# A change to a kernel

A Trainium2 kernel in raw Bass. Each change is traced through the code before it is run; then its result is given, and at the end why.

## The inputs

From the reference program:

~~~python
kernel_name = 'mk_lm_tower_d2_tok_ids256_r4_342f4c'
~~~

The reference program's inputs, by name, type and shape:

~~~text
x: int32 [32, 256]
L0_tok_W: float32 [50257, 64]
L0_attn_ln_g: float32 [64]
L0_attn_ln_b: float32 [64]
L0_attn_Wp: float32 [64, 64]
L0_attn_bp: float32 [64]
L0_attn_Wcf: float32 [64, 64]
L0_attn_bcf: float32 [64]
L0_attn_Wcb: float32 [64, 64]
L0_attn_bcb: float32 [64]
L0_attn_Wdbc_f: float32 [64, 48]
L0_attn_Wdt_f: float32 [16, 64]
L0_attn_bdt_f: float32 [64]
L0_attn_Alog_f: float32 [64, 16]
L0_attn_D_f: float32 [64]
L0_attn_Wdbc_b: float32 [64, 48]
L0_attn_Wdt_b: float32 [16, 64]
L0_attn_bdt_b: float32 [64]
L0_attn_Alog_b: float32 [64, 16]
L0_attn_D_b: float32 [64]
L0_ffn_router_w: float32 [8, 64]
L0_ffn_w1: float32 [8, 64, 64]
L0_ffn_b1: float32 [8, 64]
L0_ffn_w2: float32 [8, 64, 64]
L0_ffn_b2: float32 [8, 64]
L1_attn_ln_gamma: float32 [64]
L1_attn_ln_beta: float32 [64]
L1_attn_W_qkv: float32 [768, 64]
L1_attn_W_gate: float32 [256, 64]
L1_attn_b_gate: float32 [256]
L1_attn_W_final: float32 [64, 256]
L1_attn_b_final: float32 [64]
L1_ffn_weight: float32 [1, 8, 64, 64]
L1_ffn_proj_w: float32 [8, 64]
L1_ffn_proj_b: float32 [8]
L1_ffn_scale: float32 [1, 1, 64]
~~~

## The kernel

This version passes the check below. Parts that the changes do not touch are left out, as marked.

~~~python
from contextlib import ExitStack
import concourse.bass as bass
from concourse import mybir
F32 = mybir.dt.float32
BF16 = mybir.dt.bfloat16
I32 = mybir.dt.int32
U16 = mybir.dt.uint16
ALU = mybir.AluOpType
ACT = mybir.ActivationFunctionType
AX = mybir.AxisListType
P = 128
D = 64
SEQ = 256
BATCH = 32
GROUPS = 8
N = 512
TILES = 8
STATES = 16
DT_RANK = 16
EXPERTS = 8
HEADS = 8
HEAD_DIM = 32
EPS = 1e-5
STATE0, STATE_DT = 44, 2.5
ATT0, ATT_DT = 2, 1.7
ATT1 = ATT0 + ATT_DT * 34
BIN0, BIN_DT = ATT1 + 8, 0.7
PREP0 = 58
TAIL0 = 126
END = BIN0 + 15 + BIN_DT * (D + 2) + 1
SOFTPLUS_CAP = 40.0
RING = 3
RING_S = 4
_WIDTHS = [
# ... lines 35 to 45 left out
NCONST = _at
class Signal:
    def __init__(self, sem, per, seed=0):
        self.sem, self.per, self.seed = sem, per, seed
    def __call__(self, g, k):
        return self.sem, g * self.per + (k + self.seed)
def weave(*stages):
    at = [(next(s), i) for i, s in enumerate(stages)]
    while at:
        slot, i = min(at)
        at.remove((slot, i))
        following = next(stages[i], None)
        if following is not None:
            at.append((max(following, slot), i))
def iterations(fori, scan, experts, attention):
    weave(scan(0))
    weave(scan(1), experts(0))
    with fori(2, GROUPS) as i:
        weave(scan(i), experts(i - 1), attention(i - 2))
    weave(experts(GROUPS - 1), attention(GROUPS - 2))
    weave(attention(GROUPS - 1))
def not_first(g):
    return not isinstance(g, int) or g > 0
def bcast(ap, n):
    p, m = ap.shape
    return ap.unsqueeze(2).to_broadcast([p, m, n])
def build_tower(nc, table, ids, consts, selectors, ones_sel, w_exp, out):
    with ExitStack() as ctx:
        def sb(name, shape, dt=F32):
            return ctx.enter_context(nc.sbuf_tensor(name, shape, dt))
        signals = {}
        def sig(name, per, seed=0):
            s = Signal(ctx.enter_context(nc.semaphore(name)), per, seed)
            signals[name] = s
            return s
        cst = sb("cst", [P, NCONST])
        def C(name, i=0, w=None, rows=P):
            at, width = COL[name]
            w = width if w is None else w
            return cst[0:rows, at + i * w:at + (i + 1) * w]
# ... lines 86 to 89 left out
        idx_all = sb("idx_all", [P, (GROUPS + 1) * TILES], I32)
        idx = sb("idx", [P, TILES], I32)
        negA = sb("negA", [P, 2 * STATES])
        Wdt = sb("Wdt", [P, 2, P])
        half_bg = sb("half_bg", [P, 2])
        half_Wf = sb("half_Wf", [P, 2, D])
        emb = sb("emb", [P, N])
        hM = sb("hM", [P, N])
        hB = sb("hB", [P, N])
        stM = sb("stM", [P, 8, TILES])
        z1 = sb("z1", [P, N])
        um = sb("um", [P, 2, N])
        u = sb("u", [P, 2, N])
        r1 = um[0:96, :, :].rearrange("p j n -> p (j n)")
        SX = sb("SX", [96, 2, 2 * N], BF16)
# ... lines 105 to 108 left out
        hs = sb("hs", [P, 2, N])
        hi, mid = (bx[0:96, j, :].bitcast(BF16) for j in range(2))
        pC = sb("pC", [P, RING, N])
        xnF = pC[:, 0, :]
        xcM, sqM = pC[:, 1, :], pC[:, 2, :]
        xlM, xnM = sqM, xcM
        acc = sb("acc", [P, 2, N])
        th, sy, mF = pC, bx, hs[:, 0, :]
        hR = sb("hR", [P, N])
        xcR, sqR = sb("xcR", [P, N]), sb("sqR", [P, N])
        xR, xnR = sqR, xcR
        stR = sb("stR", [P, 8, TILES])
        aF = sb("aF", [P, N])
        nF = sb("nF", [P, N])
        rt = sb("rt", [P, 7, TILES * EXPERTS])
        rs8 = sb("rs8", [P, 9, TILES])
        comb = sb("comb", [P, TILES * EXPERTS])
        cT = nF[0:16, :]
# ... lines 127 to 138 left out
        nmx = sb("nmx", [P, RING_S, 2])
        rsum = sb("rsum", [P, RING_S, 2])
        rinv = sb("rinv", [P, RING_S, 2])
        prob = sb("prob", [P, RING_S, 2, SEQ])
        vs = sb("vs", [P, RING_S, 2, HEAD_DIM])
        xb = xcS[:, 0:N // 2].bitcast(BF16)
        G = xcS[0:96, N // 2:N].bitcast(BF16)
        sg = prob[:, :, 0, :].bitcast(BF16)
        outT = hS
        banks = [ctx.enter_context(nc.psum_tensor(f"ps{i}", [P, N], F32)) for i in range(8)]
        mb, eb, bb = ([b[:, :] for b in x] for x in (banks[0:2], banks[2:4], banks[4:8]))
        loaded = sig("loaded", 0)
        prepared = sig("prepared", 0)
        emb_landed = sig("emb_landed", 16 * TILES)
        idx_copied = sig("idx_copied", 1)
        emb_used = sig("emb_used", 1)
        chain_m, chain_e, chain_s = sig("chain_m", 3), sig("chain_e", 24), sig("chain_s", 2)
        ln_xc = [sig(f"ln_xc{i}", 1) for i in range(4)]
        ln_sq = [sig(f"ln_sq{i}", 1) for i in range(4)]
        ln_var = [sig(f"ln_var{i}", 1) for i in range(4)]
        ln_rs = [sig(f"ln_rs{i}", 6 if i in (0, 2) else 2) for i in range(4)]
        xl_ready = sig("xl_ready", 1)
        xn_ready = sig("xn_ready", 1)
        hM_ready = sig("hM_ready", 1)
        xnT_ready = sig("xnT_ready", 1)
        xnF_ready = sig("xnF_ready", 1)
        z1p_ready = sig("z1p_ready", 1)
        z1_ready = sig("z1_ready", 1)
        upre_ready = sig("upre_ready", 2)
# ... lines 168 to 192 left out
        h1_ready = sig("h1_ready", 1)
# ... lines 194 to 240 left out
        hR_done = sig("hR_done", 1)
        out_ready = sig("out_ready", 1)
        stored = sig("stored", 16, seed=16)
        LOADS = 5
        PREP_V = 3 + 3 + 8 * 6 + 1
        PREPARED = 1 + 1 + PREP_V
        block = ctx.enter_context(nc.Block())
        @block.sync
        def _(sp):
            sp.dma_start(idx_all[:, :], ids).then_inc(loaded.sem, 16)
            sp.dma_start(cst[:, :], consts).then_inc(loaded.sem, 16)
            sp.dma_start(sel[:, :, :].bitcast(U16), selectors).then_inc(loaded.sem, 16)
            sp.dma_start(ones_w[:, :, :].bitcast(U16), ones_sel).then_inc(loaded.sem, 16)
            sp.dma_start(kz[0:96, 0:8, :], w_exp).then_inc(loaded.sem, 16)
            sp.sem_inc(stored.sem, 16)
            def scan(g):
                yield 0
            def experts(g):
                yield 80
                for i in range(4):
                    sp.wait_ge(*pjA_done(g, 4 + i + 1))
                    if not_first(g):
                        sp.wait_ge(*sc_ready(g - 1, 32))
                    for r in range(4):
                        rows = slice(32 * r, 32 * r + 32)
                        sp.dma_start(kz[rows, 4 * i + r, :], kF[rows, i, :]).then_inc(kz_landed.sem, 16)
            def attention(g):
                yield END + 3
                sp.wait_ge(*out_ready(g, 1))
                start = g * P
                sp.dma_start(out[bass.ds(start, P), :], outT[:, :]).then_inc(stored.sem, 16)
            iterations(sp.Fori, scan, experts, attention)
            sp.wait_ge(*stored(GROUPS, 0))
            sp.wait_ge(*emb_landed(GROUPS + 1, 0))
        @block.gpsimd
        def _(pool):
            def gather(k):
                pool.indirect_dma_start(emb[:, k * D:(k + 1) * D], None, table,
                                        bass.IndirectOffsetOnAxis(ap=idx[:, k:k + 1], axis=0)
                                        ).then_inc(emb_landed.sem, 16)
            def root(g, i, st):
                var, rs, t, v2, r2 = (st[:, j, :] for j in range(1, 6))
                done = ln_rs[i]
                pool.wait_ge(*ln_var[i](g, 1))
                pool.tensor_tensor(t, var, C("eps64"), ALU.add).then_inc(done.sem, 1)
                pool.wait_ge(*done(g, 1))
                pool.tensor_tensor(rs, t, C("mhalf"), ALU.pow).then_inc(done.sem, 1)
                if done.per == 6:
                    pool.wait_ge(*done(g, 2))
                    pool.tensor_tensor(t, rs, rs, ALU.mult).then_inc(done.sem, 1)
                    pool.wait_ge(*done(g, 3))
                    pool.tensor_tensor(v2, t, var, ALU.mult).then_inc(done.sem, 1)
                    pool.wait_ge(*done(g, 4))
                    pool.tensor_tensor(v2, v2, C("eps"), ALU.add).then_inc(done.sem, 1)
                    pool.wait_ge(*done(g, 5))
                    pool.tensor_tensor(r2, v2, C("mhalf"), ALU.pow).then_inc(done.sem, 1)
            def normalise_again(g, i, xn, x, st):
                def tiles(ap):
                    return ap.rearrange("p (k d) -> p k d", k=TILES)
                pool.wait_ge(*ln_rs[i](g, 6))
                return pool.tensor_tensor(tiles(xn), tiles(x), bcast(st[:, 5, :], D), ALU.mult)
            pool.wait_ge(loaded.sem, 16 * LOADS)
            pool.tensor_copy(idx[:, :], idx_all[:, 0:TILES]).then_inc(idx_copied.sem, 1)
            pool.wait_ge(idx_copied.sem, 1)
            for k in range(TILES):
                gather(k)
            def scan(g):
                yield 0
                pool.wait_ge(*emb_landed(g, 16 * TILES))
                pool.wait_ge(*emb_used(g, 1))
                pool.tensor_copy(idx[:, :], idx_all[:, bass.ds(g * TILES + TILES, TILES)]).then_inc(idx_copied.sem, 1)
                yield 4.5
                pool.wait_ge(*idx_copied(g, 2))
                root(g, 0, stM)
                yield 8
                pool.wait_ge(*xl_ready(g, 1))
                normalise_again(g, 0, xnM, xlM, stM).then_inc(xn_ready.sem, 1)
                yield 10
                pool.tensor_tensor(hM[:, :], hM[:, :], xlM, ALU.add).then_inc(hM_ready.sem, 1)
                for k in range(TILES):
                    yield 14 + 3 * k
                    gather(k)
                yield STATE0 + 4
                pool.wait_ge(*delta_ready(g, 2))
                pool.tensor_tensor(du[:, 1, :], delta[:, 1, :], u[:, 1, :], ALU.mult).then_inc(du_b_ready.sem, 1)
                for d in range(2):
                    for n in range(STATES):
                        k = d * STATES + n
                        yield STATE0 + STATE_DT * k + 2.5
                        if n == 0:
                            pool.wait_ge(*acc_init(g, d + 1))
                        pool.wait_ge(*p_done(g, k + 1))
                        if n:
                            pool.wait_ge(*acc_done(g, k))
                        pool.tensor_tensor(acc[:, d, :], acc[:, d, :], pC[:, k % RING, :], ALU.add
                                           ).then_inc(acc_done.sem, 1)
            def experts(g):
                yield 4.5
                root(g, 1, stR)
                yield 10
                pool.wait_ge(*xm_ready(g, 1))
                pool.tensor_tensor(hR[:, :], hR[:, :], xR[:, :], ALU.add).then_inc(hm_ready.sem, 1)
                yield PREP0 + 4
                root(g, 2, stR)
                yield PREP0 + 8
                pool.wait_ge(*xa_ready(g, 1))
                normalise_again(g, 2, xnR[:, :], xR[:, :], stR).then_inc(xaa_ready.sem, 1)
                yield PREP0 + 9
                pool.tensor_tensor(hR[:, :], hR[:, :], xR[:, :], ALU.add).then_inc(hR_done.sem, 1)
            def attention(g):
                yield 0
                pool.wait_ge(*pjV_done(g, 4))
                for w in range(32):
                    sb_, a, r = w // 8, w // 4 % 2, w % 4
                    s, b = divmod(sb_, 2)
                    h = 4 * b + r
                    yield ATT0 + ATT_DT * w + 3.2
                    pool.wait_ge(*exp_done(g, 2 * w + 2))
                    if w >= RING_S:
                        pool.wait_ge(*ot_done(g, w - RING_S + 1))
                    pool.tensor_tensor(rinv[:, w % RING_S, :], rsum[:, w % RING_S, :], C("mone"), ALU.pow
                                       ).then_inc(rinv_ready.sem, 1)
                    pool.wait_ge(*rinv_ready(g, w + 1))
                    v = vT[:, 2 * s + a, :].rearrange("p (c m) -> p c m", c=2)[:, :, h * HEAD_DIM:(h + 1) * HEAD_DIM]
                    pool.tensor_tensor(vs[:, w % RING_S, :, :], v, bcast(rinv[:, w % RING_S, :], HEAD_DIM), ALU.mult
                                       ).then_inc(vs_ready.sem, 1)
                yield BIN0 + 4
                root(g, 3, stS)
            iterations(pool.Fori, scan, experts, attention)
        @block.tensor
        def _(pe):
            def flip(dst, src):
                for k in range(4):
                    i = pe.transpose(dst[:, k * P:(k + 1) * P], src[:, k * P:(k + 1) * P], ident)
                return i
            def mm(dst, lhsT, rhs, start=True, stop=True):
                return pe.matmul(dst, lhsT, rhs, start=start, stop=stop)
            def scan(g):
                yield 13.5
                pe.wait_ge(*xn_ready(g, 1))
                flip(mb[0], xnM).then_inc(xnT_ready.sem, 1)
                yield 16.5
                pe.wait_ge(*xnF_ready(g, 1))
                mm(mb[1], C("Wp"), xnF).then_inc(z1p_ready.sem, 1)
                for d in range(2):
                    yield 19 + d
                    if d == 0:
                        pe.wait_ge(*z1_ready(g, 1))
                    mm(mb[d], C("Wc", d, 128), z1[:, :]).then_inc(upre_ready.sem, 1)
                for d in range(2):
                    yield 27 + 5 * d
                    if d:
                        pe.wait_ge(*r1_ready(g, 1))
                    else:
                        pe.wait_ge(*u_ready(g, 2))
                    for j in range(2):
                        i = mm(mb[j][0:96, :], C("Wx", 2 * d + j, 96), u[:, d, :])
                    i.then_inc(xp_ready.sem, 1)
                for d in range(2):
                    yield 36.5 + d
                    pe.wait_ge(*r1_ready(g, 2))
                    mm(mb[d], Wdt[:, d, :], u[:, d, :]).then_inc(dpre_ready.sem, 1)
                for k in range(2 * STATES):
                    d, n = divmod(k, STATES)
                    yield STATE0 + STATE_DT * k - (1.7 if k else 1)
                    if k == 0:
                        pe.wait_ge(*delta_ready(g, 2))
                    else:
                        pe.wait_ge(*bx_done(g, k))
                    if n == 0:
                        pe.wait_ge(*sx_ready(g, d + 1))
                    mm(mb[0], sel[:, n, :], SX[:, d, 0:N]).then_inc(b_ready.sem, 1)
                    yield STATE0 + STATE_DT * k
                    if k:
                        pe.wait_ge(*p_done(g, k))
                    mm(mb[1], sel[:, n, :], SX[:, d, N:2 * N]).then_inc(c_ready.sem, 1)
                yield TAIL0 + 3
                pe.wait_ge(*m_ready(g, 1))
                flip(mb[0], mF).then_inc(mT_ready.sem, 1)
            def experts(g):
                def hidden(v):
                    if v == 1:
                        pe.wait_ge(*ls_ready(g, 1))
                    if v >= 2:
                        pe.wait_ge(*ge_ready(g, v - 1))
                    mm(eb[v % 2], C("W1", v, 128), aF[:, :]).then_inc(hp_ready.sem, 1)
                def spread(v):
                    ep, s = divmod(v, 2)
# ... lines 429 to 500 left out
            def attention(g):
# ... lines 502 to 543 left out
                pe.wait_ge(*xfF_ready(g, 2))
                mm(bb[1][0:96, :], C("proj"), aS[:, :]).then_inc(gp_ready.sem, 1)
                def expand(w):
                    if w >= 3:
                        pe.wait_ge(*sg_ready(g, w - 2))
                    o = 16 * (w % 4) + w // 4
                    mm(bb[w % 3], Wt[:, o, :], G).then_inc(w_ready.sem, 1)
                def reduce(w):
                    q, j = w % 4, w // 4
# ... lines 553 to 569 left out
            mm(mb[0][:, 0:P], C("dt_in", 0, 128, 32), C("dt_out", 0, 128, 32))
            mm(mb[1][:, 0:P], C("dt_in_b", 0, 128, 32), C("dt_out", 1, 128, 32)).then_inc(prepared.sem, 1)
            pe.wait_ge(prepared.sem, PREPARED)
            iterations(pe.Fori, scan, experts, attention)
        @block.scalar
        def _(act):
            def square(g, i, dst, src):
                act.wait_ge(*ln_xc[i](g, 1))
                act.activation(dst, src, ACT.Square).then_inc(ln_sq[i].sem, 1)
            def softplus_log(g, i):
                act.wait_ge(*um_ready(g, i + 1))
                act.activation(um[:, i % 2, :], um[:, i % 2, :], ACT.Exp).then_inc(se_ready.sem, 1)
                act.wait_ge(*se_ready(g, i + 1))
                act.activation(um[:, i % 2, :], um[:, i % 2, :], ACT.Ln, bias=1.0).then_inc(sl_ready.sem, 1)
            def scan(g):
                yield 0
                act.preload_act_table_set("natural_log_exp_and_others")
                yield 2.5
                square(g, 0, sqM, xcM)
                yield 15
                act.wait_ge(*xnT_ready(g, 1))
                act.activation(xnF, mb[0], ACT.Identity, bias=C("ln_b"), scale=C("ln_g")
                               ).then_inc(xnF_ready.sem, 1)
                yield 18
                act.wait_ge(*z1p_ready(g, 1))
                act.activation(z1[:, :], mb[1], ACT.Identity, bias=C("bp")).then_inc(z1_ready.sem, 1)
                for d in range(2):
                    yield 22.5 + 1.5 * d
                    softplus_log(g, d)
                for d in range(2):
                    yield 28.5 + 5 * d
                    act.wait_ge(*xp_ready(g, d + 1))
                    for j in range(2):
                        i = act.activation(hi[:, j * N:(j + 1) * N], mb[j][0:96, :], ACT.Copy)
                    i.then_inc(hi_ready.sem, 1)
                    yield 31.5 + 5 * d
                    act.wait_ge(*r1_ready(g, d + 1))
                    act.activation(mid, r1, ACT.Copy).then_inc(mid_ready.sem, 1)
                for d in range(2):
                    yield 39 + 1.5 * d
                    softplus_log(g, 2 + d)
                for k in range(2 * STATES):
                    d, n = divmod(k, STATES)
                    yield STATE0 + STATE_DT * k - 2
                    if n == 0:
                        act.wait_ge(*delta_ready(g, d + 1))
                    if n >= RING:
                        act.wait_ge(*h_done(g, k - RING + 1))
                    cols = slice(1, SEQ) if d == 0 else slice(0, SEQ - 1)
                    src = delta[:, d, :].rearrange("p (a t) -> p a t", a=2)[:, :, cols]
                    dst = dA[:, d, n % RING, :].rearrange("p (a t) -> p a t", a=2)[:, :, cols]
                    act.activation(dst, src, ACT.Exp, scale=negA[:, k:k + 1]).then_inc(dA_ready.sem, 1)
                yield TAIL0
                act.wait_ge(*acc_done(g, 2 * STATES))
                for d, src in enumerate((acc[:, 0, :], acc[:, 1, :], z1[:, :])):
                    act.activation(th[:, d, :], src, ACT.Tanh, scale=0.5).then_inc(th_ready.sem, 1)
            def experts(g):
                yield 2.5
                square(g, 1, sqR[:, :], xcR[:, :])
                yield 10.5
                act.wait_ge(*xmT_ready(g, 1))
                act.activation(aF[:, :], eb[0], ACT.Copy).then_inc(xmF_ready.sem, 1)
                def hidden():
                    for v in range(8):
# ... lines 634 to 645 left out
                act.wait_ge(*mo_mm(g, 8))
                act.activation(aF[:, :], eb[1], ACT.Copy).then_inc(moF_ready.sem, 1)
                yield PREP0 + 2
                square(g, 2, sqR[:, :], xcR[:, :])
                yield PREP0 + 9.5
                act.wait_ge(*xaT_ready(g, 1))
                act.activation(aF[:, :], eb[0], ACT.Copy).then_inc(xaF_ready.sem, 1)
                yield PREP0 + 14.5
                act.wait_ge(*xaT_ready(g, 2))
# ... lines 655 to 672 left out
            def attention(g):
                for w in range(32):
                    yield ATT0 + ATT_DT * w + 2
                    act.wait_ge(*nmx_ready(g, w + 1))
                    if w >= RING_S:
                        act.wait_ge(*ot_done(g, w - RING_S + 1))
                    for c in range(2):
                        act.activation(prob[:, w % RING_S, c, :], bb[w % 3][:, c * SEQ:(c + 1) * SEQ], ACT.Exp,
                                       bias=nmx[:, w % RING_S, c:c + 1], accum_out=rsum[:, w % RING_S, c:c + 1]
                                       ).then_inc(exp_done.sem, 1)
                yield ATT1 + 4
                act.wait_ge(*fo_ready(g, 1))
                act.activation(aS[:, :], bb[0], ACT.Identity, bias=C("bf")).then_inc(foF_ready.sem, 1)
                yield BIN0 + 2
                square(g, 3, sqS[:, :], xcS[:, :])
                yield BIN0 + 10.5
                act.wait_ge(*xfT_ready(g, 1))
                act.activation(aS[:, :], bb[0], ACT.Copy).then_inc(xfF_ready.sem, 1)
                act.activation(xb, bb[0], ACT.Sign).then_inc(xfF_ready.sem, 1)
                for w in range(D):
                    yield BIN0 + 15.5 + BIN_DT * w
                    act.wait_ge(*w_ready(g, w + 1))
                    if w >= RING_S:
                        act.wait_ge(*red_done(g, w - RING_S + 1))
                    act.activation(sg[:, w % RING_S, :], bb[w % 3], ACT.Sign).then_inc(sg_ready.sem, 1)
                yield END
                act.wait_ge(*red_done(g, D))
                act.activation(aS[:, :], bb[3], ACT.Identity, bias=0.0, scale=C("scale")).then_inc(yF_ready.sem, 1)
            act.wait_ge(loaded.sem, 16 * LOADS)
            act.activation(negA[:, :], C("Alog"), ACT.Exp).then_inc(prepared.sem, 1)
            act.wait_ge(prepared.sem, PREPARED)
            iterations(act.Fori, scan, experts, attention)
        @block.vector
        def _(dve):
            tt, ts, stt, red = dve.tensor_tensor, dve.tensor_scalar, dve.scalar_tensor_tensor, dve.tensor_reduce
            steps = {}
            def link(chain, g, ins):
                steps[chain] = steps.get(chain, 0) % chain.per + 1
                ins.then_inc(chain.sem, 1)
                dve.wait_ge(*chain(g, steps[chain]))
            def tiles(ap):
                return ap.rearrange("p (k d) -> p k d", k=TILES)
            def centre(chain, g, i, h, xc, st):
                link(chain, g, red(st[:, 0, :], tiles(h), AX.X, ALU.add))
                stt(tiles(xc), bcast(st[:, 0, :], D), -1.0 / D, tiles(h), ALU.mult, ALU.add).then_inc(ln_xc[i].sem, 1)
            def square_sum(g, i, sq, st):
                dve.wait_ge(*ln_sq[i](g, 1))
                red(st[:, 1, :], tiles(sq), AX.X, ALU.add).then_inc(ln_var[i].sem, 1)
            def normalise(g, i, x, xc, st):
                dve.wait_ge(*ln_rs[i](g, 2))
                return stt(tiles(x), tiles(xc), float(D) ** 0.5, bcast(st[:, 2, :], D), ALU.mult, ALU.mult)
            def clip(g, i, x, src, bias):
                ts(x, src, bias, None, ALU.add).then_inc(lin_ready.sem, 1)
                dve.wait_ge(*lin_ready(g, i + 1))
                ts(um[:, i % 2, :], x, SOFTPLUS_CAP, None, ALU.min).then_inc(um_ready.sem, 1)
            def softplus(g, i, x):
                dve.wait_ge(*sl_ready(g, i + 1))
                return tt(x, x, um[:, i % 2, :], ALU.max)
            def scan(g):
                def weigh_b(k):
                    d = k // STATES
                    dve.wait_ge(*b_ready(g, k + 1))
                    dve.wait_ge(*(du_b_ready if d else du_f_ready)(g, 1))
                    tt(bx[:, k % 2, :], du[:, d, :], mb[0], ALU.mult).then_inc(bx_done.sem, 1)
                yield 0
                dve.wait_ge(*emb_landed(g, 16 * TILES))
                if not_first(g):
                    dve.wait_ge(*h1_ready(g - 1, 1))
                tt(hM[:, :], emb[:, :], C("pe"), ALU.add).then_inc(emb_used.sem, 1)
                yield 1
                dve.wait_ge(*emb_used(g, 1))
                centre(chain_m, g, 0, hM[:, :], xcM, stM)
                yield 4
                square_sum(g, 0, sqM, stM)
                yield 7
                normalise(g, 0, xlM, xcM, stM).then_inc(xl_ready.sem, 1)
                for d in range(2):
                    yield 21 + 1.5 * d
                    dve.wait_ge(*upre_ready(g, d + 1))
                    clip(g, d, u[:, d, :], mb[d], C("bc", d, 1))
                for d in range(2):
                    yield 24.5 + 1.5 * d
                    softplus(g, d, u[:, d, :]).then_inc(u_ready.sem, 1)
                dve.wait_ge(*u_ready(g, 2))
                for d in range(2):
                    yield 30 + 5 * d
                    dve.wait_ge(*hi_ready(g, d + 1))
                    if d:
                        dve.wait_ge(*sx_ready(g, 1))
                    for j in range(2):
                        i = stt(r1[:, j * N:(j + 1) * N], hi[:, j * N:(j + 1) * N], C("n1", rows=96),
                                mb[j][0:96, :], ALU.mult, ALU.add)
                    i.then_inc(r1_ready.sem, 1)
                    yield 33 + 5 * d
                    dve.wait_ge(*r1_ready(g, d + 1))
                    dve.wait_ge(*mid_ready(g, d + 1))
                    stt(SX[:, d, :], mid, C("n2", rows=96), r1, ALU.mult, ALU.add).then_inc(sx_ready.sem, 1)
                for d in range(2):
                    yield 38 + d
                    if d == 0:
                        dve.wait_ge(*sx_ready(g, 2))
                    dve.wait_ge(*dpre_ready(g, d + 1))
                    clip(g, 2 + d, delta[:, d, :], mb[d], C("bdt", d, 1))
                yield 40.5
                for d in range(2):
                    ts(acc[:, d, :], u[:, d, :], C("Dskip", d, 1), None, ALU.mult).then_inc(acc_init.sem, 1)
                for d in range(2):
                    yield 41.5 + d
                    softplus(g, 2 + d, delta[:, d, :]).then_inc(delta_ready.sem, 1)
                dve.wait_ge(*delta_ready(g, 1))
                tt(du[:, 0, :], delta[:, 0, :], u[:, 0, :], ALU.mult).then_inc(du_f_ready.sem, 1)
                yield STATE0
                weigh_b(0)
                for k in range(2 * STATES):
# ... lines 787 to 795 left out
                    yield STATE0 + STATE_DT * k + 1.8
                    dve.wait_ge(*c_ready(g, k + 1))
                    dve.wait_ge(*h_done(g, k + 1))
                    if k == 2:
                        dve.wait_ge(*hM_ready(g, 1))
                    if k >= RING:
                        dve.wait_ge(*acc_done(g, k - RING + 1))
                    tt(pC[:, k % RING, :], hs[:, k % 2, :], mb[1], ALU.mult).then_inc(p_done.sem, 1)
                yield TAIL0 + 2
                dve.wait_ge(*acc_done(g, 2 * STATES))
                dve.wait_ge(*th_ready(g, 3))
                dve.wait_ge(*z1_ready(g, 1))
                stt(sy[:, 0, :], th[:, 0, :], 1.0, acc[:, 0, :], ALU.add, ALU.mult)
                link(chain_m, g, stt(sy[:, 1, :], th[:, 1, :], 1.0, acc[:, 1, :], ALU.add, ALU.mult))
                stt(th[:, 2, :], th[:, 2, :], 1.0, z1[:, :], ALU.add, ALU.mult)
                link(chain_m, g, tt(sy[:, 0, :], sy[:, 0, :], sy[:, 1, :], ALU.add))
                stt(mF, sy[:, 0, :], 0.25, th[:, 2, :], ALU.mult, ALU.mult).then_inc(m_ready.sem, 1)
                yield TAIL0 + 5
                dve.wait_ge(*mT_ready(g, 1))
                dve.wait_ge(*hM_ready(g, 1))
                tt(hB[:, :], hM[:, :], mb[0], ALU.add).then_inc(h1_ready.sem, 1)
            def experts(g):
                e8 = EXPERTS
                def t3(j):
                    return rt[:, j, :].rearrange("p (k e) -> p k e", e=e8)
                yield 0.2
                dve.wait_ge(*h1_ready(g, 1))
                if not_first(g):
                    dve.wait_ge(*hS_ready(g - 1, 1))
                link(chain_e, g, dve.tensor_copy(hR[:, :], hB[:, :]))
                yield 1
                centre(chain_e, g, 1, hR[:, :], xcR[:, :], stR)
                yield 4
                square_sum(g, 1, sqR[:, :], stR)
                yield 7.5
                normalise(g, 1, xR[:, :], xcR[:, :], stR).then_inc(xm_ready.sem, 1)
                mx, sm, ri, m1, i1, m2, i2, dn, rd = (rs8[:, j, :] for j in range(9))
                logits = eb[1][:, 0:TILES * e8].rearrange("p (k e) -> p k e", e=e8)
# ... lines 834 to 836 left out
                link(chain_e, g, red(mx, logits, AX.X, ALU.max))
                tt(t3(0), logits, bcast(mx, e8), ALU.subtract).then_inc(ls_ready.sem, 1)
                yield 16
                dve.wait_ge(*le_ready(g, 1))
# ... lines 841 to 887 left out
            def attention(g):
                def row_max(w):
                    dve.wait_ge(*sc_ready(g, w + 1))
                    red(nmx[:, w % RING_S, :], bb[w % 3].rearrange("p (c t) -> p c t", c=2), AX.X, ALU.max,
                        negate=True).then_inc(nmx_ready.sem, 1)
                yield 0
                dve.wait_ge(*hR_done(g, 1))
                if not_first(g):
                    dve.wait_ge(*stored(g, 0))
                dve.tensor_copy(hS[:, :], hR[:, :]).then_inc(hS_ready.sem, 1)
                for w in range(33):
                    if w < 32:
                        yield ATT0 + ATT_DT * w + 1.2
                        row_max(w)
                    if w >= 8 and w % 8 == 0:
                        i = w // 8 - 1
                        yield ATT0 + ATT_DT * (w - 1) + 4
                        dve.wait_ge(*ot_done(g, 8 * i + 8))
                        dve.wait_ge(*pjA_done(g, 8 + i + 1))
                        stt(og[:, i, :], thg[:, i, :], 1.0, bb[3], ALU.add, ALU.mult).then_inc(og_ready.sem, 1)
                yield BIN0
                dve.wait_ge(*foT_ready(g, 1))
                link(chain_s, g, tt(hS[:, :], hS[:, :], bb[1], ALU.add))
                centre(chain_s, g, 3, hS[:, :], xcS[:, :], stS)
                yield BIN0 + 3.5
                square_sum(g, 3, sqS[:, :], stS)
                yield BIN0 + 7.5
                normalise(g, 3, xS[:, :], xcS[:, :], stS).then_inc(xf_ready.sem, 1)
                yield BIN0 + 13.5
                dve.wait_ge(*gp_ready(g, 1))
                ts(G, bb[1][0:96, :], C("pb", rows=96), 0.0, ALU.add, ALU.is_gt).then_inc(G_ready.sem, 1)
                for w in range(D):
                    yield BIN0 + 16 + BIN_DT * w
                    if w == 0:
                        dve.wait_ge(*xfF_ready(g, 2))
                    dve.wait_ge(*sg_ready(g, w + 1))
                    tt(sg[:, w % RING_S, :], sg[:, w % RING_S, :], xb, ALU.mult).then_inc(zz_ready.sem, 1)
                yield END + 2
                dve.wait_ge(*yT_ready(g, 1))
                tt(outT[:, :], hS[:, :], bb[0], ALU.add).then_inc(out_ready.sem, 1)
            dve.wait_ge(loaded.sem, 16 * LOADS)
            dve.memset(dA[:, :, :, :], 0.0).then_inc(prepared.sem, 1)
            ts(half_bg[:, :], C("bg"), 0.5, None, ALU.mult).then_inc(prepared.sem, 1)
            ts(half_Wf[:, :, :].rearrange("p b d -> p (b d)"), C("Wf"), 0.5, None, ALU.mult).then_inc(prepared.sem, 1)
            dve.wait_ge(prepared.sem, 3 + 1 + 1)
            ts(negA[:, :], negA[:, :], -1.0, None, ALU.mult).then_inc(prepared.sem, 1)
            for d in range(2):
                dve.tensor_copy(Wdt[:, d, :], mb[d][:, 0:P]).then_inc(prepared.sem, 1)
            n = 3 + 1 + 1 + 3
            for q in range(8):
# ... lines 938 to 947 left out
                for s in range(2):
                    ts(Wt[:, 8 * q:8 * q + 8, s * D:(s + 1) * D], w.rearrange("p (o i) -> p o i", i=D),
                       C("w_s", s, 1, 96), None, ALU.mult).then_inc(prepared.sem, 1)
                n += 2
            dve.wait_ge(prepared.sem, n)
            dve.memset(kz[:, :, :], 0.0).then_inc(prepared.sem, 1)
            assert n + 1 == PREPARED, n
            iterations(dve.Fori, scan, experts, attention)
            assert all(steps[c] == c.per for c in steps), {k: v for k, v in zip("mes", steps.values())}
def layout(inputs):
    import numpy as np
    f = np.float32
    c = np.zeros((P, NCONST), f)
    def at(name, i=0, w=None):
        a, width = COL[name]
        w = width if w is None else w
        return c[:, a + i * w:a + (i + 1) * w]
# ... lines 965 to 1025 left out
    at("iota")[:] = np.tile(np.arange(EXPERTS, dtype=f), TILES)
# ... lines 1027 to 1051 left out
def kernel(**inputs):
# ... lines 1053 to 1057 left out
    args = [nc.dram_tensor(k, a.shape, mybir.dt.from_np(a.dtype), kind="ExternalInput").ap()
            for k, a in arrays.items()]
    args.append(nc.dram_tensor("out", (GROUPS * P, N), F32, kind="ExternalOutput").ap())
# ... lines 1061 to 1065 left out
~~~

## The check

Each version is built for the chip and then run in the instruction-level simulator with its race detector on. The run must end, and the outputs must be finite and agree with the reference within bounds. A version can fail by a data race, a semaphore race, a deadlock, NaN or inf, wrong values, a read of memory that it has not written, or a refusal by the build. The simulator fills memory that was never written with NaN and refuses most reads of bytes that still belong to an earlier tile. The race detector takes semaphore waits and drains, with what follows from them, as order. Queue order serves between TensorE's matmuls and transposes, except in the row-tile case below; on another engine it does not order a compute instruction's write after an earlier compute instruction's read, whatever the distance. It also counts as data races, when nothing orders them, two engines on one PSUM bank and 32-partition quadrant, reads included; two matmuls from different row tiles of one tiling mode into one bank and quadrant; and two Pool instructions in which different Q7 cores both read or both write the same 16 partitions, the cores being counted from each operand's start partition. A wait on an engine's compute instruction covers its earlier compute instructions. Most reads of SBUF or PSUM bytes last written under another tensor's name are refused, padding included.

## Change 1, to the kernel above

~~~diff
--- before.py
+++ after.py
@@ -1,4 +1,5 @@
 from contextlib import ExitStack
+from itertools import chain
 import concourse.bass as bass
 from concourse import mybir
 F32 = mybir.dt.float32
@@ -21,12 +22,13 @@
 HEADS = 8
 HEAD_DIM = 32
 EPS = 1e-5
-STATE0, STATE_DT = 44, 2.5
+STATE0, STATE_DT = 26, 2.5
 ATT0, ATT_DT = 2, 1.7
 ATT1 = ATT0 + ATT_DT * 34
 BIN0, BIN_DT = ATT1 + 8, 0.7
 PREP0 = 58
-TAIL0 = 126
+EMB0 = 98
+TAIL0 = 108
 END = BIN0 + 15 + BIN_DT * (D + 2) + 1
 SOFTPLUS_CAP = 40.0
 RING = 3
@@ -57,11 +59,12 @@
         following = next(stages[i], None)
         if following is not None:
             at.append((max(following, slot), i))
-def iterations(fori, scan, experts, attention):
-    weave(scan(0))
-    weave(scan(1), experts(0))
+def iterations(fori, embed, scan, experts, attention):
+    weave(embed(0))
+    weave(scan(0), embed(1))
+    weave(scan(1), chain(experts(0), embed(2)))
     with fori(2, GROUPS) as i:
-        weave(scan(i), experts(i - 1), attention(i - 2))
+        weave(scan(i), chain(experts(i - 1), embed(i + 1)), attention(i - 2))
     weave(experts(GROUPS - 1), attention(GROUPS - 2))
     weave(attention(GROUPS - 1))
 def not_first(g):
@@ -93,10 +96,10 @@
         Wdt = sb("Wdt", [P, 2, P])
         half_bg = sb("half_bg", [P, 2])
         half_Wf = sb("half_Wf", [P, 2, D])
-        emb = sb("emb", [P, N])
+        hN = sb("hN", [P, N])
+        z1N = sb("z1N", [P, N])
+        stM = sb("stM", [P, 8, TILES])
         hM = sb("hM", [P, N])
-        hB = sb("hB", [P, N])
-        stM = sb("stM", [P, 8, TILES])
         z1 = sb("z1", [P, N])
         um = sb("um", [P, 2, N])
         u = sb("u", [P, 2, N])
@@ -109,9 +112,6 @@
         hs = sb("hs", [P, 2, N])
         hi, mid = (bx[0:96, j, :].bitcast(BF16) for j in range(2))
         pC = sb("pC", [P, RING, N])
-        xnF = pC[:, 0, :]
-        xcM, sqM = pC[:, 1, :], pC[:, 2, :]
-        xlM, xnM = sqM, xcM
         acc = sb("acc", [P, 2, N])
         th, sy, mF = pC, bx, hs[:, 0, :]
         hR = sb("hR", [P, N])
@@ -120,6 +120,7 @@
         stR = sb("stR", [P, 8, TILES])
         aF = sb("aF", [P, N])
         nF = sb("nF", [P, N])
+        xcM, sqM, xlM, xnM, xnF = xcR[:, :], sqR[:, :], sqR[:, :], xcR[:, :], aF[:, :]
         rt = sb("rt", [P, 7, TILES * EXPERTS])
         rs8 = sb("rs8", [P, 9, TILES])
         comb = sb("comb", [P, TILES * EXPERTS])
@@ -139,6 +140,7 @@
         nmx = sb("nmx", [P, RING_S, 2])
         rsum = sb("rsum", [P, RING_S, 2])
         rinv = sb("rinv", [P, RING_S, 2])
+        spare = sb("spare", [P, TILES])
         prob = sb("prob", [P, RING_S, 2, SEQ])
         vs = sb("vs", [P, RING_S, 2, HEAD_DIM])
         xb = xcS[:, 0:N // 2].bitcast(BF16)
@@ -151,15 +153,20 @@
         prepared = sig("prepared", 0)
         emb_landed = sig("emb_landed", 16 * TILES)
         idx_copied = sig("idx_copied", 1)
-        emb_used = sig("emb_used", 1)
-        chain_m, chain_e, chain_s = sig("chain_m", 3), sig("chain_e", 24), sig("chain_s", 2)
+        pe_added = sig("pe_added", 1)
+        h_moved = sig("h_moved", 1)
+        z1_moved = sig("z1_moved", 1)
+        h1_moved = sig("h1_moved", 1)
+        chain_0, chain_m = sig("chain_0", 1), sig("chain_m", 2)
+        chain_e, chain_s = sig("chain_e", 23), sig("chain_s", 2)
         ln_xc = [sig(f"ln_xc{i}", 1) for i in range(4)]
         ln_sq = [sig(f"ln_sq{i}", 1) for i in range(4)]
         ln_var = [sig(f"ln_var{i}", 1) for i in range(4)]
         ln_rs = [sig(f"ln_rs{i}", 6 if i in (0, 2) else 2) for i in range(4)]
         xl_ready = sig("xl_ready", 1)
         xn_ready = sig("xn_ready", 1)
-        hM_ready = sig("hM_ready", 1)
+        hN_ready = sig("hN_ready", 1)
+        spare_done = sig("spare_done", 1)
         xnT_ready = sig("xnT_ready", 1)
         xnF_ready = sig("xnF_ready", 1)
         z1p_ready = sig("z1p_ready", 1)
@@ -253,6 +260,8 @@
             sp.dma_start(ones_w[:, :, :].bitcast(U16), ones_sel).then_inc(loaded.sem, 16)
             sp.dma_start(kz[0:96, 0:8, :], w_exp).then_inc(loaded.sem, 16)
             sp.sem_inc(stored.sem, 16)
+            def embed(g):
+                yield 0
             def scan(g):
                 yield 0
             def experts(g):
@@ -269,13 +278,13 @@
                 sp.wait_ge(*out_ready(g, 1))
                 start = g * P
                 sp.dma_start(out[bass.ds(start, P), :], outT[:, :]).then_inc(stored.sem, 16)
-            iterations(sp.Fori, scan, experts, attention)
+            iterations(sp.Fori, embed, scan, experts, attention)
             sp.wait_ge(*stored(GROUPS, 0))
             sp.wait_ge(*emb_landed(GROUPS + 1, 0))
         @block.gpsimd
         def _(pool):
             def gather(k):
-                pool.indirect_dma_start(emb[:, k * D:(k + 1) * D], None, table,
+                pool.indirect_dma_start(hN[:, k * D:(k + 1) * D], None, table,
                                         bass.IndirectOffsetOnAxis(ap=idx[:, k:k + 1], axis=0)
                                         ).then_inc(emb_landed.sem, 16)
             def root(g, i, st):
@@ -304,21 +313,23 @@
             pool.wait_ge(idx_copied.sem, 1)
             for k in range(TILES):
                 gather(k)
-            def scan(g):
-                yield 0
-                pool.wait_ge(*emb_landed(g, 16 * TILES))
-                pool.wait_ge(*emb_used(g, 1))
-                pool.tensor_copy(idx[:, :], idx_all[:, bass.ds(g * TILES + TILES, TILES)]).then_inc(idx_copied.sem, 1)
-                yield 4.5
-                pool.wait_ge(*idx_copied(g, 2))
+            def embed(g):
+                yield EMB0 + 4.5
                 root(g, 0, stM)
-                yield 8
+                yield EMB0 + 8
                 pool.wait_ge(*xl_ready(g, 1))
                 normalise_again(g, 0, xnM, xlM, stM).then_inc(xn_ready.sem, 1)
-                yield 10
-                pool.tensor_tensor(hM[:, :], hM[:, :], xlM, ALU.add).then_inc(hM_ready.sem, 1)
+                yield EMB0 + 10
+                pool.tensor_tensor(hN[:, :], hN[:, :], xlM, ALU.add).then_inc(hN_ready.sem, 1)
+            def scan(g):
+                yield 0.5
+                pool.wait_ge(*emb_landed(g, 16 * TILES))
+                pool.tensor_copy(idx[:, :], idx_all[:, bass.ds(g * TILES + TILES, TILES)]).then_inc(idx_copied.sem, 1)
+                pool.wait_ge(*idx_copied(g, 2))
+                pool.wait_ge(*h_moved(g, 1))
+                pool.tensor_tensor(spare[:, :], C("eps"), C("eps"), ALU.mult).then_inc(spare_done.sem, 1)
                 for k in range(TILES):
-                    yield 14 + 3 * k
+                    yield 3 + 4 * k
                     gather(k)
                 yield STATE0 + 4
                 pool.wait_ge(*delta_ready(g, 2))
@@ -366,7 +377,7 @@
                                        ).then_inc(vs_ready.sem, 1)
                 yield BIN0 + 4
                 root(g, 3, stS)
-            iterations(pool.Fori, scan, experts, attention)
+            iterations(pool.Fori, embed, scan, experts, attention)
         @block.tensor
         def _(pe):
             def flip(dst, src):
@@ -375,20 +386,21 @@
                 return i
             def mm(dst, lhsT, rhs, start=True, stop=True):
                 return pe.matmul(dst, lhsT, rhs, start=start, stop=stop)
+            def embed(g):
+                yield EMB0 + 13.5
+                pe.wait_ge(*xn_ready(g, 1))
+                flip(eb[0], xnM).then_inc(xnT_ready.sem, 1)
+                yield EMB0 + 16.5
+                pe.wait_ge(*xnF_ready(g, 1))
+                mm(eb[1], C("Wp"), xnF).then_inc(z1p_ready.sem, 1)
             def scan(g):
-                yield 13.5
-                pe.wait_ge(*xn_ready(g, 1))
-                flip(mb[0], xnM).then_inc(xnT_ready.sem, 1)
-                yield 16.5
-                pe.wait_ge(*xnF_ready(g, 1))
-                mm(mb[1], C("Wp"), xnF).then_inc(z1p_ready.sem, 1)
-                for d in range(2):
-                    yield 19 + d
+                for d in range(2):
+                    yield 1 + d
                     if d == 0:
                         pe.wait_ge(*z1_ready(g, 1))
-                    mm(mb[d], C("Wc", d, 128), z1[:, :]).then_inc(upre_ready.sem, 1)
-                for d in range(2):
-                    yield 27 + 5 * d
+                    mm(mb[d], C("Wc", d, 128), z1N[:, :]).then_inc(upre_ready.sem, 1)
+                for d in range(2):
+                    yield 9 + 5 * d
                     if d:
                         pe.wait_ge(*r1_ready(g, 1))
                     else:
@@ -397,7 +409,7 @@
                         i = mm(mb[j][0:96, :], C("Wx", 2 * d + j, 96), u[:, d, :])
                     i.then_inc(xp_ready.sem, 1)
                 for d in range(2):
-                    yield 36.5 + d
+                    yield 18.5 + d
                     pe.wait_ge(*r1_ready(g, 2))
                     mm(mb[d], Wdt[:, d, :], u[:, d, :]).then_inc(dpre_ready.sem, 1)
                 for k in range(2 * STATES):
@@ -570,7 +582,7 @@
             mm(mb[0][:, 0:P], C("dt_in", 0, 128, 32), C("dt_out", 0, 128, 32))
             mm(mb[1][:, 0:P], C("dt_in_b", 0, 128, 32), C("dt_out", 1, 128, 32)).then_inc(prepared.sem, 1)
             pe.wait_ge(prepared.sem, PREPARED)
-            iterations(pe.Fori, scan, experts, attention)
+            iterations(pe.Fori, embed, scan, experts, attention)
         @block.scalar
         def _(act):
             def square(g, i, dst, src):
@@ -581,32 +593,37 @@
                 act.activation(um[:, i % 2, :], um[:, i % 2, :], ACT.Exp).then_inc(se_ready.sem, 1)
                 act.wait_ge(*se_ready(g, i + 1))
                 act.activation(um[:, i % 2, :], um[:, i % 2, :], ACT.Ln, bias=1.0).then_inc(sl_ready.sem, 1)
+            def embed(g):
+                yield EMB0 + 2.5
+                if not isinstance(g, int) or g > 1:
+                    act.wait_ge(*hR_done(g - 2, 1))
+                square(g, 0, sqM, xcM)
+                yield EMB0 + 15
+                act.wait_ge(*xnT_ready(g, 1))
+                act.activation(xnF, eb[0], ACT.Identity, bias=C("ln_b"), scale=C("ln_g")
+                               ).then_inc(xnF_ready.sem, 1)
+                yield EMB0 + 18
+                act.wait_ge(*z1p_ready(g, 1))
+                if not_first(g):
+                    act.wait_ge(*z1_moved(g - 1, 1))
+                act.activation(z1N[:, :], eb[1], ACT.Identity, bias=C("bp")).then_inc(z1_ready.sem, 1)
             def scan(g):
                 yield 0
                 act.preload_act_table_set("natural_log_exp_and_others")
-                yield 2.5
-                square(g, 0, sqM, xcM)
-                yield 15
-                act.wait_ge(*xnT_ready(g, 1))
-                act.activation(xnF, mb[0], ACT.Identity, bias=C("ln_b"), scale=C("ln_g")
-                               ).then_inc(xnF_ready.sem, 1)
-                yield 18
-                act.wait_ge(*z1p_ready(g, 1))
-                act.activation(z1[:, :], mb[1], ACT.Identity, bias=C("bp")).then_inc(z1_ready.sem, 1)
-                for d in range(2):
-                    yield 22.5 + 1.5 * d
+                for d in range(2):
+                    yield 4.5 + 1.5 * d
                     softplus_log(g, d)
                 for d in range(2):
-                    yield 28.5 + 5 * d
+                    yield 10.5 + 5 * d
                     act.wait_ge(*xp_ready(g, d + 1))
                     for j in range(2):
                         i = act.activation(hi[:, j * N:(j + 1) * N], mb[j][0:96, :], ACT.Copy)
                     i.then_inc(hi_ready.sem, 1)
-                    yield 31.5 + 5 * d
+                    yield 13.5 + 5 * d
                     act.wait_ge(*r1_ready(g, d + 1))
                     act.activation(mid, r1, ACT.Copy).then_inc(mid_ready.sem, 1)
                 for d in range(2):
-                    yield 39 + 1.5 * d
+                    yield 21 + 1.5 * d
                     softplus_log(g, 2 + d)
                 for k in range(2 * STATES):
                     d, n = divmod(k, STATES)
@@ -701,7 +718,7 @@
             act.wait_ge(loaded.sem, 16 * LOADS)
             act.activation(negA[:, :], C("Alog"), ACT.Exp).then_inc(prepared.sem, 1)
             act.wait_ge(prepared.sem, PREPARED)
-            iterations(act.Fori, scan, experts, attention)
+            iterations(act.Fori, embed, scan, experts, attention)
         @block.vector
         def _(dve):
             tt, ts, stt, red = dve.tensor_tensor, dve.tensor_scalar, dve.scalar_tensor_tensor, dve.tensor_reduce
@@ -728,34 +745,40 @@
             def softplus(g, i, x):
                 dve.wait_ge(*sl_ready(g, i + 1))
                 return tt(x, x, um[:, i % 2, :], ALU.max)
+            def embed(g):
+                yield EMB0
+                dve.wait_ge(*emb_landed(g, 16 * TILES))
+                tt(hN[:, :], hN[:, :], C("pe"), ALU.add).then_inc(pe_added.sem, 1)
+                yield EMB0 + 1
+                dve.wait_ge(*pe_added(g, 1))
+                centre(chain_0, g, 0, hN[:, :], xcM, stM)
+                yield EMB0 + 4
+                square_sum(g, 0, sqM, stM)
+                yield EMB0 + 7
+                normalise(g, 0, xlM, xcM, stM).then_inc(xl_ready.sem, 1)
             def scan(g):
                 def weigh_b(k):
                     d = k // STATES
                     dve.wait_ge(*b_ready(g, k + 1))
                     dve.wait_ge(*(du_b_ready if d else du_f_ready)(g, 1))
                     tt(bx[:, k % 2, :], du[:, d, :], mb[0], ALU.mult).then_inc(bx_done.sem, 1)
-                yield 0
-                dve.wait_ge(*emb_landed(g, 16 * TILES))
+                yield 0.5
+                dve.wait_ge(*hN_ready(g, 1))
                 if not_first(g):
-                    dve.wait_ge(*h1_ready(g - 1, 1))
-                tt(hM[:, :], emb[:, :], C("pe"), ALU.add).then_inc(emb_used.sem, 1)
-                yield 1
-                dve.wait_ge(*emb_used(g, 1))
-                centre(chain_m, g, 0, hM[:, :], xcM, stM)
-                yield 4
-                square_sum(g, 0, sqM, stM)
-                yield 7
-                normalise(g, 0, xlM, xcM, stM).then_inc(xl_ready.sem, 1)
-                for d in range(2):
-                    yield 21 + 1.5 * d
+                    dve.wait_ge(*h1_moved(g - 1, 1))
+                dve.tensor_copy(hM[:, :], hN[:, :]).then_inc(h_moved.sem, 1)
+                dve.wait_ge(*z1_ready(g, 1))
+                dve.tensor_copy(z1[:, :], z1N[:, :]).then_inc(z1_moved.sem, 1)
+                for d in range(2):
+                    yield 3 + 1.5 * d
                     dve.wait_ge(*upre_ready(g, d + 1))
                     clip(g, d, u[:, d, :], mb[d], C("bc", d, 1))
                 for d in range(2):
-                    yield 24.5 + 1.5 * d
+                    yield 6.5 + 1.5 * d
                     softplus(g, d, u[:, d, :]).then_inc(u_ready.sem, 1)
                 dve.wait_ge(*u_ready(g, 2))
                 for d in range(2):
-                    yield 30 + 5 * d
+                    yield 12 + 5 * d
                     dve.wait_ge(*hi_ready(g, d + 1))
                     if d:
                         dve.wait_ge(*sx_ready(g, 1))
@@ -763,21 +786,21 @@
                         i = stt(r1[:, j * N:(j + 1) * N], hi[:, j * N:(j + 1) * N], C("n1", rows=96),
                                 mb[j][0:96, :], ALU.mult, ALU.add)
                     i.then_inc(r1_ready.sem, 1)
-                    yield 33 + 5 * d
+                    yield 15 + 5 * d
                     dve.wait_ge(*r1_ready(g, d + 1))
                     dve.wait_ge(*mid_ready(g, d + 1))
                     stt(SX[:, d, :], mid, C("n2", rows=96), r1, ALU.mult, ALU.add).then_inc(sx_ready.sem, 1)
                 for d in range(2):
-                    yield 38 + d
+                    yield 20 + d
                     if d == 0:
                         dve.wait_ge(*sx_ready(g, 2))
                     dve.wait_ge(*dpre_ready(g, d + 1))
                     clip(g, 2 + d, delta[:, d, :], mb[d], C("bdt", d, 1))
-                yield 40.5
+                yield 22.5
                 for d in range(2):
                     ts(acc[:, d, :], u[:, d, :], C("Dskip", d, 1), None, ALU.mult).then_inc(acc_init.sem, 1)
                 for d in range(2):
-                    yield 41.5 + d
+                    yield 23.5 + d
                     softplus(g, 2 + d, delta[:, d, :]).then_inc(delta_ready.sem, 1)
                 dve.wait_ge(*delta_ready(g, 1))
                 tt(du[:, 0, :], delta[:, 0, :], u[:, 0, :], ALU.mult).then_inc(du_f_ready.sem, 1)
@@ -796,15 +819,13 @@
                     yield STATE0 + STATE_DT * k + 1.8
                     dve.wait_ge(*c_ready(g, k + 1))
                     dve.wait_ge(*h_done(g, k + 1))
-                    if k == 2:
-                        dve.wait_ge(*hM_ready(g, 1))
                     if k >= RING:
                         dve.wait_ge(*acc_done(g, k - RING + 1))
                     tt(pC[:, k % RING, :], hs[:, k % 2, :], mb[1], ALU.mult).then_inc(p_done.sem, 1)
                 yield TAIL0 + 2
                 dve.wait_ge(*acc_done(g, 2 * STATES))
                 dve.wait_ge(*th_ready(g, 3))
-                dve.wait_ge(*z1_ready(g, 1))
+                dve.wait_ge(*z1_moved(g, 1))
                 stt(sy[:, 0, :], th[:, 0, :], 1.0, acc[:, 0, :], ALU.add, ALU.mult)
                 link(chain_m, g, stt(sy[:, 1, :], th[:, 1, :], 1.0, acc[:, 1, :], ALU.add, ALU.mult))
                 stt(th[:, 2, :], th[:, 2, :], 1.0, z1[:, :], ALU.add, ALU.mult)
@@ -812,8 +833,8 @@
                 stt(mF, sy[:, 0, :], 0.25, th[:, 2, :], ALU.mult, ALU.mult).then_inc(m_ready.sem, 1)
                 yield TAIL0 + 5
                 dve.wait_ge(*mT_ready(g, 1))
-                dve.wait_ge(*hM_ready(g, 1))
-                tt(hB[:, :], hM[:, :], mb[0], ALU.add).then_inc(h1_ready.sem, 1)
+                dve.wait_ge(*h_moved(g, 1))
+                tt(hM[:, :], hM[:, :], mb[0], ALU.add).then_inc(h1_ready.sem, 1)
             def experts(g):
                 e8 = EXPERTS
                 def t3(j):
@@ -822,8 +843,9 @@
                 dve.wait_ge(*h1_ready(g, 1))
                 if not_first(g):
                     dve.wait_ge(*hS_ready(g - 1, 1))
-                link(chain_e, g, dve.tensor_copy(hR[:, :], hB[:, :]))
+                dve.tensor_copy(hR[:, :], hM[:, :]).then_inc(h1_moved.sem, 1)
                 yield 1
+                dve.wait_ge(*h1_moved(g, 1))
                 centre(chain_e, g, 1, hR[:, :], xcR[:, :], stR)
                 yield 4
                 square_sum(g, 1, sqR[:, :], stR)
@@ -952,7 +974,7 @@
             dve.wait_ge(prepared.sem, n)
             dve.memset(kz[:, :, :], 0.0).then_inc(prepared.sem, 1)
             assert n + 1 == PREPARED, n
-            iterations(dve.Fori, scan, experts, attention)
+            iterations(dve.Fori, embed, scan, experts, attention)
             assert all(steps[c] == c.per for c in steps), {k: v for k, v in zip("mes", steps.values())}
 def layout(inputs):
     import numpy as np
~~~

### Trace

1. The diff, in order.
- Constants: STATE0 goes from 44 to 26, TAIL0 from 126 to 108, and EMB0 = 98 is new.
- `iterations`: adds an `embed` stage. `embed(0)` runs alone, `embed(1)` beside `scan(0)`, `embed(2)` after `experts(0)`, and `embed(i+1)` after `experts(i-1)`.
- Buffers: `emb` and `hB` go; `hN`, `z1N` and `spare` come. `xcM/sqM/xlM/xnM/xnF` move from `pC` to `xcR/sqR/aF`.
- Semaphores: `emb_used` and `hM_ready` go; `pe_added, h_moved, z1_moved, h1_moved, chain_0, hN_ready, spare_done` come. `chain_m` goes 3 to 2 and `chain_e` 24 to 23.
- SP: an empty `embed`.
- Pool: the gather targets `hN`; the root, second normalisation and residual add move to `embed`. `scan` refills `idx`, waits for `h_moved`, writes `spare` and gathers.
- PE: flip and Wp move to `eb[0]`, `eb[1]`. `scan` starts at slot 1 with Wc into `mb[0]`, `mb[1]`, reading `z1N`.
- ACT: square, xnF and z1 move to `embed`, with waits on `hR_done(g-2)` and `z1_moved(g-1)`.
- DVE: `embed` is new; `scan` copies `hN` to `hM` and `z1N` to `z1`. The tail adds `mb[0]` into `hM`, and `experts` copies `hM` to `hR` with `h1_moved`.

2. Counts. `chain_m` loses the link in `centre` (now `chain_0`), leaving two links in the tail, which equals 2. `chain_e` loses the `hR` copy link: 24 - 1 = 23. `chain_0` has one link per embed, and embed is traced in embed(0), embed(1), embed(2) and the loop body; `steps % 1 + 1` is always 1. These close.

3. Gathers. The prologue issues 8 DMAs and `scan(0..7)` issue 64 more, so `emb_landed` ends at 9*128 = 1152. `embed(8)` waits for `emb_landed(8, 128)` = 1152, and `idx_all` has 9*8 columns. `scan(g)` waits for `emb_landed(g,128)` before it rewrites `idx`, and for `idx_copied(g,2)` = g+2: the prologue gives 1, and g+1 copies give g+2. The count is right, and batches do not overlap on the semaphore.

4. `hN` reuse. The gather for g+1 comes after `pool.wait_ge(*h_moved(g, 1))`. The DVE copy behind `h_moved` waited for `hN_ready(g,1)`, so both the Pool add and the DVE read are finished. It closes on that wait. `spare` multiplies `C("eps")`, whose width serves an add with [P, 8] operands in `root`; operands and destination are SBUF, legal on Pool.

5. `hM`. `scan(g)` waits for `h1_moved(g-1,1)` before overwriting it. On DVE, experts(g-1) at slot 0.2 comes before scan(g) at 0.5, so the increment is issued ahead of the wait. There is no deadlock.

6. `z1N`. ACT rewrites it in embed(g) after `z1_moved(g-1)` and `z1p_ready(g)`. The latter is a later PE instruction than the Wc matmuls that read z1N for g-1, and a wait on an engine's compute instruction covers its earlier compute instructions. It closes.

7. `eb[0]` in embed. PE waits for `xn_ready(g)`, which rests on `xl_ready` (DVE) and, through `ln_sq`, on ACT. Both of those come after the experts instructions of the same chain on their engines. It closes.

8. `mb[0]` at the group change. The last reader in group g-1 is DVE's `tt(hM[:, :], hM[:, :], mb[0], ALU.add).then_inc(h1_ready.sem, 1)` at slot 113. The next writer is PE's `mm(mb[d], C("Wc", d, 128), z1N[:, :])` at slot 1 of scan(g), behind `pe.wait_ge(*z1_ready(g, 1))`. Does `z1_ready(g)` carry `h1_ready(g-1)`?

9. Before the change it did. DVE waited for `h1_ready(g - 1, 1)` before starting the layernorm, whose chain ended in `xn_ready`, and PE wrote `mb[0]` only after that. Now that wait is gone from DVE's scan.

10. Take g = 1. PE's order is: slot 111 `flip(mb[0], mF)` with `mT_ready(0)`; slot 111.5 wait `xn_ready(1)`, flip to `eb[0]`; slot 114.5 wait `xnF_ready(1)`, Wp; then scan(1), slot 1, wait `z1_ready(1)`, Wc into `mb[0]`.
DVE's order is: slots 98 to 105 embed(1), ending in `xl_ready(1)`; slot 110 tail, `m_ready(0)`; slot 113 wait `mT_ready(0)`, read `mb[0]`, `h1_ready(0)`.
`z1_ready(1)` rests on `z1p_ready(1)` (PE) and `z1_moved(0)` (DVE, slot 0.5 of scan(0)). `xnF_ready(1)` rests on `xnT_ready(1)`, and `xn_ready(1)` on `xl_ready(1)` at slot 105. The latest DVE event PE knows is `m_ready(0)`. The slot-113 read lies after all of them.

11. Could another stage supply the edge? weave(scan(0), embed(1)) has no attention or experts. In the next weave, scan(1) writes `mb[0]` at slot 1. PE's experts(0) lines are left out in part. Its first data, `xm_ready(0)`, is made by DVE at slot 7.5, after DVE's `dve.wait_ge(*z1_ready(g, 1))` and the h1 copy; the printed ACT consumer of the transpose sits at 10.5. A PE wait for it before slot 1 would not fit this schedule. No printed or added PE line waits for `h1_ready` or `h1_moved`. Groups from g = 3 on may be covered by attention's `zz_ready` (DVE slots up to 127.9), whose PE consumer is left out; g = 1 and g = 2 have no attention to help.

12. So PE's write and DVE's read of bank `mb[0]`, all quadrants, are unordered. The Trainium skill's PSUM page says two engines on one bank and quadrant need semaphore guarding and that the hardware does not arbitrate. The bytes also form an unordered write after read.

13. Remaining place: `sqR` at the end. Pool's `hN += xlM` for embed(8) reads `sqR`; only DVE's scan waits for `hN_ready`, and there is no scan(8). In the last weave, ACT's `square(g, 1, sqR[:, :], xcR[:, :])` of experts(7) waits for `ln_xc[1](7)`. `xn_ready(8)` covers the instruction before the add, not the add. Pool's next engine instruction is `root(7, 1)`, itself behind this square. No printed edge orders the add before the write, so this is a second race of the same class. `xcR` there is ordered through PE, whose later `yT_ready(5)` DVE waits for at slot 132.

14. Other aliases. `pC` at k = 0..2 was guarded by `hM_ready`, but the layernorm no longer uses it, and the `th` reads of g-1 are ordered by `m_ready` and `mT_ready`. `z1` is rewritten after `th_ready(3)` was waited on by DVE itself. These close.

15. Forecast: no count error or cycle appears in the printed lines. The removed `h1_ready(g-1)` dependency leaves `mb[0]` unprotected from scan(0) to scan(1), met first, and `sqR` is exposed at the end. The expected failure is a data race.

Verdict before the run: it fails with a data race (chance of passing: 6 in 100).

### Result

The version failed with a data race.

~~~text
PsumBankConflict: PSUM bank conflict (core 0): PE WRITE(ps0) and the earlier DVE READ(ps0) both use PSUM bank 0, partitions 0-31, and nothing orders them: the earlier instruction is DVE instruction #190 and engine PE is only synchronized with DVE instructions through #189.
Prior Instruction I-6492 : DVE TensorTensor wait:S[h_moved]>=1 out=[dt.float32@hM_set:[[512, 128], [1, 512]]] in=[dt.float32@hM_set:[[512, 128], [1, 512]], dt.float32@ps0_set:[[512, 128], [1, 512]]] op=AluOpType.add  update:S[h1_ready]++1
Current Instruction I-1627 :  PE Matmult wait:S[z1_ready]>=2 out=[dt.float32@ps0_set:[[512, 128], [1, 512]]] in=[dt.float32@z1N_set:[[512, 128], [1, 512]], dt.float32@cst_set+384:[[5892, 128], [1, 128]]] start_tensor_calc=True stop_tensor_calc=True tile_size=(128, 128) tile_position=(0, 0)  update:S[upre_ready]++1
~~~

## Trying a fix

Steps 8 to 12 found this fault. The message's I-6492, DVE #190, reads `ps0` (`mb[0]`) and raises `h1_ready`; the Wc matmul I-1627 waits only for `z1_ready` >= 2, knowing DVE through #189. Step 13's missing `hN_ready` edge before experts(7) is mended too.

~~~diff
--- before.py
+++ after.py
@@ -399,4 +399,6 @@
                     if d == 0:
                         pe.wait_ge(*z1_ready(g, 1))
+                        if not_first(g):
+                            pe.wait_ge(*h1_ready(g - 1, 1))
                     mm(mb[d], C("Wc", d, 128), z1N[:, :]).then_inc(upre_ready.sem, 1)
                 for d in range(2):
@@ -847,4 +849,5 @@
                 yield 1
                 dve.wait_ge(*h1_moved(g, 1))
+                dve.wait_ge(*hN_ready(g, 2))
                 centre(chain_e, g, 1, hR[:, :], xcR[:, :], stR)
                 yield 4
~~~

The PE wait puts each Wc matmul after the tail's read of `mb[0]`; that read needs only the earlier flip, so no cycle. `hN_ready(g, 2)` counts the add of `embed(g + 1)`, always traced one weave earlier, reaching 9 at experts(7); ACT's write of `sqR` inherits it through `ln_xc[1]`. No increment is added, so counts stay. The remaining risk is a race hidden in left-out expert or attention lines that share `aF`, `eb` or `xcR`. Chance of passing: 77 in 100.

The patched version passed the check.

The run confirms that the two waits pass the check, though not on a chip. The `h1_ready` wait cures the fault; the overlap on `mb[0]` that it gives up was illegal. ACT could wait in `embed` before writing `z1N` instead. The `hN_ready` hunk, not tested alone, repeats `scan(g + 1)`'s wait except for `experts(7)`. "needs only the earlier flip" is false: the read also waits for `h_moved`.

## Why change 1 failed

The deciding rule is in the check and on the Trainium skill's PSUM page: two engines on one bank and quadrant must be ordered.

Before the change, DVE waited for `h1_ready(g - 1, 1)` before the layernorm, and `xn_ready` carried that to PE. The new `h1_moved` wait guards only the `hM` copy.

A chip is exposed too: the page says that such an overlap raises `PSUM_COLLISION` and that colliding reads mostly get wrong data. How often the two overlap there is not run.

The trace in hindsight. The forecast was right, by the true cause: steps 8 to 10 decided it, and the message confirms the pair, the group and the `z1_ready` wait.

Step 14 is false in "`pC` at k = 0..2 was guarded by `hM_ready`": the removed wait stood under `if k == 2:`, so it came after the writes for k = 0 and 1.

Step 11 rested partly on left-out PE lines of experts; the message settles that nothing there supplied the edge for g = 1. Step 7 leaned on left-out experts lines as well.

Step 13 is false in "In the last weave": `experts(7)` runs in `weave(experts(GROUPS - 1), attention(GROUPS - 2))`, and one more weave, `weave(attention(GROUPS - 1))`, follows it.

Step 13's second race, Pool's read of `sqR` for `embed(8)` against ACT's square of `experts(7)`, was not reported by any run. The patched version orders the add first, through `dve.wait_ge(*hN_ready(g, 2))` and `ln_xc[1]`; its pass does not show whether left-out lines already did.

To carry over. When a stage is moved ahead of the previous group's tail, check for each PSUM bank that the tail reads or writes whether the remaining waits still order the next access by another engine after it. Check also the last group, where the stage that used to wait for the moved work no longer runs.
